# A change to a kernel

A Trainium2 kernel in raw Bass. Each change is traced through the code before it is run; then its result is given, and at the end why.

## The inputs

From the reference program:

~~~python
kernel_name = 'mk_seq_postln_d2_jaxref_r8_0b02cb'
~~~

The reference program's inputs, by name, type and shape:

~~~text
L0_attn_x: float32 [32, 256, 128]
L0_attn_W_in: float32 [256, 128]
L0_attn_conv_w: float32 [128, 4]
L0_attn_conv_b: float32 [128]
L0_attn_W_dt: float32 [128, 128]
L0_attn_b_dt: float32 [128]
L0_attn_A_log: float32 [128, 16]
L0_attn_Bp: float32 [128, 16]
L0_attn_Cp: float32 [128, 16]
L0_attn_Dp: float32 [128]
L0_attn_W_out: float32 [128, 128]
L0_ffn_w1_w: float32 [512, 128]
L0_ffn_w1_s: float32 [512]
L0_ffn_w2_w: float32 [512, 128]
L0_ffn_w2_s: float32 [512]
L0_ffn_h1_w: float32 [512, 512]
L0_ffn_h1_s: float32 [512]
L0_ffn_h2_w: float32 [512, 512]
L0_ffn_h2_s: float32 [512]
L0_ffn_w3_w: float32 [128, 512]
L0_ffn_w3_s: float32 [128]
L1_attn_Wq: float32 [128, 1024]
L1_attn_Wk: float32 [128, 1024]
L1_attn_Wv: float32 [128, 1024]
L1_attn_W_pre_th: float32 [16, 16]
L1_attn_W_post_th: float32 [16, 16]
L1_attn_mem_k: float32 [16, 4, 64]
L1_attn_mem_v: float32 [16, 4, 64]
L1_attn_head_scale_params: float32 [1, 16, 1, 1]
L1_attn_Wg: float32 [128, 1024]
L1_attn_bg: float32 [1024]
L1_attn_Wo: float32 [1024, 128]
L1_ffn_w1_w: float32 [512, 128]
L1_ffn_w1_s: float32 [512]
L1_ffn_w2_w: float32 [512, 128]
L1_ffn_w2_s: float32 [512]
L1_ffn_h1_w: float32 [512, 512]
L1_ffn_h1_s: float32 [512]
L1_ffn_h2_w: float32 [512, 512]
L1_ffn_h2_s: float32 [512]
L1_ffn_w3_w: float32 [128, 512]
L1_ffn_w3_s: float32 [128]
~~~

## The kernel

This version passes the check below. Parts that the changes do not touch are left out, as marked.

~~~python
from contextlib import ExitStack
import numpy as np
import concourse.bass as bass
from concourse import mybir
F32 = mybir.dt.float32
ALU = mybir.AluOpType
ACT = mybir.ActivationFunctionType
P = 128
SEQS, SEQ = 32, 256
STATES, TAPS = 16, 4
HID = 512
HC = HID // P
HEADS, DH, MEM, TOPK = 16, 64, 4, 64
INNER = HEADS * DH
IC = INNER // P
KEYS = MEM + SEQ
QG = P // HEADS
GROUPS = SEQ // QG
QK_SCALE = 10.0
LN_EPS = 1e-5
NORM_EPS = 1e-12
MASKED = float(np.finfo(np.float32).min)
HALF = GROUPS // 2
W_LO, W_HI = MEM + P, KEYS
def seen_by(group):
    return MEM + QG * (group + 1)
class Engine:
    def __init__(self, engine, sem):
        self.engine, self.sem, self.count, self.waited = engine, sem, 0, {}
    def wait(self, *marks):
        for sem, value in marks:
            if self.waited.get(sem.name, 0) < value:
                self.waited[sem.name] = value
                self.engine.wait_ge(sem, value)
    def do(self, step):
        self.count += 1
        step(self.engine).then_inc(self.sem, 1)
        return (self.sem, self.count)
    def quiet(self, step):
        step(self.engine)
class Dma:
    def __init__(self, sem):
        self.sem, self.count = sem, 0
    def start(self, queue, out, in_):
        self.count += 16
        queue.engine.dma_start(out, in_).then_inc(self.sem, 16)
        return (self.sem, self.count)
class Banks:
    def __init__(self, banks):
        self.banks, self.at, self.freed = banks, 0, [None] * len(banks)
    def take(self, engine):
        n = self.at % len(self.banks)
        self.at += 1
        if self.freed[n] == "open":
            raise AssertionError("a PSUM bank is taken before its reader is queued")
        if self.freed[n] is not None:
            engine.wait(self.freed[n])
        self.freed[n] = "open"
        return self.banks[n], n
    def free(self, n, mark):
        self.freed[n] = mark
DEBUG, TOT = True, {}
BLOCKED = "blocked"
def interleave(actors):
    live = [[gen, lag, per] for gen, per, lag in actors]
    stuck = set()
    while live:
        ready = [a for a in live if id(a) not in stuck]
        if not ready:
            raise AssertionError("every actor is blocked")
        a = min(ready, key=lambda a: a[1])
        said = next(a[0], "ended")
        if said == "ended":
            live.remove(a)
            stuck.clear()
        elif said == BLOCKED:
            stuck.add(id(a))
        else:
            a[1] += (1 if said is None else said) / a[2]
            stuck.clear()
            if DEBUG: TOT[a[0].__name__] = TOT.get(a[0].__name__, 0) + (1 if said is None else said)
def program(nc, d, out):
    with ExitStack() as ctx:
        n_sem = [0]
        def sem(name):
            n_sem[0] += 1
            return ctx.enter_context(nc.semaphore(name))
        def sb(name, shape, dt=F32, scope=ctx):
            return scope.enter_context(nc.sbuf_tensor(name, shape, dt))
        pe, act = Engine(nc.tensor, sem("pe_done")), Engine(nc.scalar, sem("act_done"))
        dve, pool = Engine(nc.vector, sem("dve_done")), Engine(nc.gpsimd, sem("pool_done"))
        sp = Engine(nc.sync, sem("sp_done"))
        bank = [ctx.enter_context(nc.psum_tensor(f"bank{i}", [P, 512], F32)) for i in range(8)]
        x_mid = nc.dram_tensor("x_mid", [P, SEQS * SEQ], F32).ap()
        def matmul(o, l, r, start=True, stop=True):
            return lambda e: e.matmul(o, l, r, start=start, stop=stop)
        weights = {0: Dma(sem("weights0_in")), 1: Dma(sem("weights1_in"))}
        def load(name, shape, scope=ctx, block=0):
            t = sb("w_" + name, shape, scope=scope)
            return t, weights[block].start(sp, t[:], d[name])
        ident, _ = load("ident", [P, P])
        meanmat, consts_in = load("meanmat", [P, P])
        eps = sb("eps", [P, 1])
        eps_set = pool.do(lambda e: e.memset(eps[:], LN_EPS))
        ln_cen = [sb(f"ln_cen{i}", [P, SEQ]) for i in range(2)]
        ln_sq = [sb(f"ln_sq{i}", [P, SEQ]) for i in range(2)]
        ln_sd = [sb(f"ln_sd{i}", [P, 2]) for i in range(2)]
        ln_rs = [sb(f"ln_rs{i}", [P, 2]) for i in range(2)]
        def layer_norm(r, r_ready, slot, banks, result, result_free=()):
            cen, sq, sd, rs = ln_cen[slot], ln_sq[slot], ln_sd[slot], ln_rs[slot]
            pe.wait(r_ready)
            mean, n = banks.take(pe)
            meaned = pe.do(matmul(mean[:, 0:SEQ], meanmat[:], r))
            yield
            dve.wait(meaned)
            centred = dve.do(lambda e: e.tensor_tensor(cen[:], r, mean[:, 0:SEQ], ALU.subtract))
            banks.free(n, centred)
            act.wait(centred)
            squared = act.do(lambda e: e.activation(sq[:], cen[:], ACT.Square))
            yield
            pe.wait(squared)
            var, n = banks.take(pe)
            for t in range(2):
                step = matmul(var[:, t:t + 1], sq[:, t * P:(t + 1) * P], meanmat[:, 0:1])
                varied = pe.do(step)
            yield
            act.wait(varied, eps_set)
            rooted = act.do(lambda e: e.activation(sd[:], var[:, 0:2], ACT.Sqrt, bias=eps[:, 0:1]))
            banks.free(n, rooted)
            dve.wait(rooted)
            inverted = dve.do(lambda e: e.reciprocal(rs[:], sd[:]))
            yield
            pe.wait(inverted)
            spread, n = banks.take(pe)
            for t in range(2):
                step = matmul(spread[:, t * P:(t + 1) * P], rs[:, t:t + 1].to_broadcast([P, P]), ident[:])
                spreaded = pe.do(step)
            yield
            dve.wait(spreaded, *result_free)
            normed = dve.do(lambda e: e.tensor_tensor(result, cen[:], spread[:, 0:SEQ], ALU.mult))
            banks.free(n, normed)
            return normed
        def load_ffn(b, scope):
            w, block = {}, int(b[1])
            w["w1"], _ = load(f"{b}w1", [P, HID], scope, block)
            w["w2"], _ = load(f"{b}w2", [P, HID], scope, block)
            for k in ("h1", "h2"):
                w[k], _ = load(b + k, [P, HC, HID], scope, block)
            w["w3"], _ = load(f"{b}w3", [P, HC, P], scope, block)
            w["s"], w["in"] = load(f"{b}s", [P, 4 * HC + 1], scope, block)
            return w
        def ffn(w, h, x, x_ready, banks, r_free, r):
# ... lines 153 to 181 left out
            for k, layer, dst in ((2, "h1", h["b"]), (3, "h2", h["a"])):
                pe.wait(ready)
                for m2 in range(HC // 2):
                    o, n = banks.take(pe)
                    for m in range(2):
# ... lines 187 to 193 left out
                        yield
                    act.wait(made)
                    for m in range(2):
                        ready = act.do(lambda e, m=m: e.activation(dst[:, 2 * m2 + m, :], o[:, m * SEQ:(m + 1) * SEQ],
# ... lines 198 to 200 left out
                src = dst
            pe.wait(ready)
            o, n = banks.take(pe)
            for c in range(HC):
# ... lines 205 to 209 left out
            yield
            dve.wait(made, *r_free)
            added = dve.do(lambda e: e.scalar_tensor_tensor(out=r, in0=o[:, 0:SEQ], scalar=w["s"][:, 4 * HC:4 * HC + 1],
                                                            in1=x, op0=ALU.mult, op1=ALU.add))
            banks.free(n, added)
            return added
        with ExitStack() as blk:
# ... lines 217 to 249 left out
            NX = 3
# ... lines 251 to 257 left out
            ND = 4
# ... lines 259 to 261 left out
            r0 = sb0("r0", [P, SEQ])
            x_a = [sb0(f"x_a{i}", [P, SEQ]) for i in range(2)]
            r1 = sb0("r1", [P, SEQ])
            x_b = [sb0(f"x_b{i}", [P, SEQ]) for i in range(2)]
            out_slot = [Dma(sem(f"mid_out{i}")) for i in range(2)]
            h0 = {"act": sb0("h_act", [P, 2, SEQ]), "a": sb0("h_a", [P, HC, SEQ]), "b": sb0("h_b", [P, HC, SEQ]), "free": ()}
            pads = [pool.do(lambda e, t=t: e.memset(t[:, 0:4], 0.0)) for t in x_in]
            front_banks, scan_banks, ffn_banks = Banks(bank[0:2]), Banks(bank[2:5]), Banks(bank[5:8])
            front_banks.free(0, conv_ready)
            m = {}
            def mixer_front():
                for b in range(SEQS):
                    i = b % NX
                    xt = x_in[i]
                    if b >= NX:
                        while ("x_used", b - NX) not in m:
                            yield BLOCKED
                        sp.wait(m["x_used", b - NX])
                    loaded = x_slot[i].start(sp, xt[:, 4:], d["xT"][:, b * SEQ:(b + 1) * SEQ])
                    pe.wait(loaded, conv_ready, pads[i], w0_in)
                    conv, cn = front_banks.take(pe)
                    for k in range(TAPS):
                        step = matmul(conv[:, 0:SEQ], w_conv[:, k, :], xt[:, 1 + k:1 + k + SEQ], start=k == 0, stop=k == TAPS - 1)
                        if k < TAPS - 1:
                            pe.quiet(step)
                        else:
                            conved = pe.do(step)
                    resed = pe.do(matmul(conv[:, SEQ:2 * SEQ], w_res[:], xt[:, 4:]))
                    yield
                    act.wait(resed)
                    if b >= NX:
                        while ("y_gated", b - NX) not in m:
                            yield BLOCKED
                        act.wait(m["y_gated", b - NX])
                    xc_made = act.do(lambda e: e.activation(xc[i][:], conv[:, 0:SEQ], ACT.Silu, bias=conv_b))
                    m["sres", b] = act.do(lambda e: e.activation(sres[i][:], conv[:, SEQ:2 * SEQ], ACT.Silu))
                    front_banks.free(cn, m["sres", b])
                    yield
                    pe.wait(xc_made)
                    dt, dn = front_banks.take(pe)
                    dted = pe.do(matmul(dt[:, 0:SEQ], w_dt[:], xc[i][:]))
                    yield
                    va, e_, u, lu, rl = sp_t
                    act.wait(dted)
                    if b:
                        act.wait(m["delta", b - 1])
                    absed = act.do(lambda e: e.activation(va[:], dt[:, 0:SEQ], ACT.Abs, bias=b_dt))
                    act.wait(absed)
                    exped = act.do(lambda e: e.activation(e_[:], va[:], ACT.Exp, scale=-1.0))
                    dve.wait(absed)
                    relued = dve.do(lambda e: e.tensor_scalar(rl[:], dt[:, 0:SEQ], b_dt, 0.0, ALU.add, ALU.max))
                    yield
                    dve.wait(exped)
                    front_banks.free(dn, relued)
                    u_made = dve.do(lambda e: e.tensor_scalar(u[:], e_[:], 1.0, None, ALU.add))
                    act.wait(u_made)
                    logged = act.do(lambda e: e.activation(lu[:], u[:], ACT.Ln))
                    dve.wait(u_made)
                    erred = dve.do(lambda e: e.scalar_tensor_tensor(out=va[:], in0=u[:], scalar=1.0, in1=e_[:],
                                                                    op0=ALU.subtract, op1=ALU.subtract))
                    dve.wait(erred, relued)
                    part = dve.do(lambda e: e.tensor_tensor(rl[:], rl[:], va[:], ALU.subtract))
                    yield
                    dve.wait(part, logged)
                    m["delta", b] = dve.do(lambda e: e.tensor_tensor(delta[i][:], rl[:], lu[:], ALU.add))
                    dve.wait(m["delta", b], xc_made)
                    m["dx", b] = dve.do(lambda e: e.tensor_tensor(dx[i][:], delta[i][:], xc[i][:], ALU.mult))
                    m["xc", b] = xc_made
                    yield
            scanned_by = [None] * ND
            summed_by = [None] * ND
            def scan():
                k = 0
                for b in range(SEQS):
                    i = b % NX
                    while ("dx", b) not in m:
                        yield BLOCKED
                    y, yn = scan_banks.take(pe)
                    pe.wait(m["xc", b], mix_ready)
                    pe.quiet(matmul(y[:, 0:SEQ], mix_d[:, STATES, :], xc[i][:], start=True, stop=False))
                    scans = []
                    for s in range(STATES + 1):
                        if s < STATES:
                            j = k % ND
                            act.wait(m["delta", b], a_ready, *([scanned_by[j]] if scanned_by[j] else []))
                            decayed = act.do(lambda e, s=s, j=j: e.activation(dA[j][:], delta[i][:], ACT.Exp, scale=neg_a[:, s:s + 1]))
                            dve.wait(decayed, m["dx", b], *([summed_by[j]] if summed_by[j] else []))
                            scanned = dve.do(lambda e, j=j: e.tensor_tensor_scan(hs[j][:], dA[j][:], dx[i][:], 0.0, ALU.mult, ALU.add))
                            scanned_by[j] = scanned
                            scans.append((j, scanned))
                            k += 1
                        if s >= 1:
                            j, scanned = scans[s - 1]
                            pe.wait(scanned)
                            summed = pe.do(matmul(y[:, 0:SEQ], mix_d[:, s - 1, :], hs[j][:], start=False, stop=s == STATES))
                            summed_by[j] = summed
                        if s % 2:
                            yield
                    dve.wait(summed, m["sres", b])
                    gated = dve.do(lambda e: e.tensor_tensor(z[:], y[:, 0:SEQ], sres[i][:], ALU.mult))
                    m["y_gated", b] = gated
                    scan_banks.free(yn, gated)
                    yield
                    pe.wait(gated)
                    o, n = scan_banks.take(pe)
                    projected = pe.do(matmul(o[:, 0:SEQ], w_out[:], z[:]))
                    yield
                    dve.wait(projected)
                    added = dve.do(lambda e: e.tensor_tensor(r0[:], o[:, 0:SEQ], x_in[i][:, 4:], ALU.add))
                    scan_banks.free(n, added)
                    m["x_used", b] = added
                    free = ()
                    if b >= 2:
                        while ("x_a_used", b - 2) not in m:
                            yield BLOCKED
                        free = (m["x_a_used", b - 2],)
                    m["x_a", b] = yield from layer_norm(r0[:], added, 0, scan_banks, x_a[b % 2][:], free)
                    yield
            def ffn0():
                for b in range(SEQS):
                    while ("x_a", b) not in m:
                        yield BLOCKED
                    added = yield from ffn(w0, h0, x_a[b % 2][:], m["x_a", b], ffn_banks, (), r1[:])
                    m["x_a_used", b] = added
                    free = (m["mid", b - 2],) if b >= 2 else ()
                    normed = yield from layer_norm(r1[:], added, 1, ffn_banks, x_b[b % 2][:], free)
                    sp.wait(normed)
                    m["mid", b] = out_slot[b % 2].start(sp, x_mid[:, b * SEQ:(b + 1) * SEQ], x_b[b % 2][:])
                    yield
            interleave([(mixer_front(), 6, -1), (scan(), 16, 0), (ffn0(), 25, 1)])
            block0_stored = [m["mid", SEQS - 2], m["mid", SEQS - 1]]
            block0_ended = [(x.sem, x.count) for x in (pe, act, dve, pool)]
        for engine in (sp, pe, act, dve, pool):
            engine.wait(*block0_ended, *block0_stored)
        with ExitStack() as blk:
            sb1 = lambda name, shape: sb(name, shape, scope=blk)
            wq, _ = load("wq", [P, INNER], blk, 1)
            wk, _ = load("wk", [P, INNER], blk, 1)
            wv, _ = load("wv", [P, INNER], blk, 1)
            wg, _ = load("wg", [P, INNER], blk, 1)
            wo, _ = load("wo", [P, IC, P], blk, 1)
            esel, _ = load("esel", [P, IC, HEADS], blk, 1)
            mask, _ = load("mask", [P, QG], blk, 1)
            hv, _ = load("hv", [P, 2 * IC], blk, 1)
            mk, _ = load("mk", [HEADS * MEM, 2 * DH], blk, 1)
            w1 = load_ffn("f1", blk)
# ... lines 408 to 411 left out
            post_zero = pool.do(lambda e: e.memset(post[:], 0.0))
            sp.wait(pre_zero, post_zero)
            mixes = Dma(sem("mixes_in"))
            for q in range(QG):
# ... lines 416 to 418 left out
            LO = HALF * W_LO
            T8 = sb1("T8", [P, LO + HALF * W_HI + 4 * (W_HI + QG)])
            def row(g):
                return g * W_LO if g < HALF else LO + (g - HALF) * W_HI
            def scores(g, a=0, z=None):
                z = seen_by(g) if z is None else z
                return T8[:, row(g) + a:row(g) + z]
            SN = sb1("SN", [P, HEADS, KEYS])
# ... lines 427 to 433 left out
            V = sb1("V", [P, 3, INNER])
# ... lines 435 to 439 left out
            NXB = 3
            xb = [sb1(f"xb{i}", [P, MEM + SEQ]) for i in range(NXB)]
            x_slot = [Dma(sem(f"xb{i}")) for i in range(NXB)]
            NE = 4
            E = [sb1(f"E{i}", [P, KEYS]) for i in range(NE)]
            W = [sb1(f"W{i}", [P, KEYS]) for i in range(2)]
# ... lines 446 to 462 left out
            KM = HEADS * MEM
# ... lines 464 to 474 left out
            dve.wait(mkr)
            mkr = dve.do(lambda e: e.tensor_scalar(sq[1][0:KM, 0:P], mk[:], rk[0:KM, 3:4], None, ALU.mult))
            pe.wait(mkr)
            mkr = pe.do(lambda e: e.transpose(bank[0][:, 0:KM], sq[1][0:KM, 0:P], ident[0:KM, 0:KM]))
            dve.wait(mkr)
            for half in range(2):
                rows = slice(half * DH, (half + 1) * DH)
                src = bank[0][rows, 0:KM].rearrange("p (c two m) -> p c two m", two=2, m=MEM)[:, :, half, :]
                memk_ready = dve.do(lambda e, rows=rows, src=src: e.tensor_copy(kT[rows, :, 0:MEM], src))
            hh = sb1("hh", [P, 2 * IC])
            halved = dve.do(lambda e: e.tensor_scalar(hh[:], hv[:], 0.5, None, ALU.mult))
            dve.wait(halved)
            for c in range(IC):
                wo_ready = dve.do(lambda e, c=c: e.tensor_scalar(wo[:, c, :], wo[:, c, :], hh[:, c:c + 1], None, ALU.mult))
            banksA, banksD, banksT, banksC = Banks(bank[0:2]), Banks(bank[2:4]), Banks(bank[4:6]), Banks(bank[6:8])
            banksA.free(0, memk_ready)
            m = {}
            def once(key):
                while key not in m:
                    yield BLOCKED
                return m[key]
            def attention_front():
                for b in range(SEQS):
                    x = xb[b % NXB]
                    if b >= NXB:
                        sp.wait((yield from once(("x_used", b - NXB))))
                    loaded = x_slot[b % NXB].start(sp, x[:, MEM:], x_mid[:, b * SEQ:(b + 1) * SEQ])
                    pe.wait(loaded, w1_in, *zeroed)
                    q_sums, qsn = None, None
                    act.wait(zeroed[1])
                    for c2 in range(IC // 2):
                        o, n = banksA.take(pe)
                        for c in range(2):
                            at = (2 * c2 + c) * P
                            made = pe.do(matmul(o[:, c * SEQ:(c + 1) * SEQ], wq[:, at:at + P], x[:, MEM:]))
                        yield
                        s = sq[c2 % 2]
                        act.wait(made, *m.get(("sq_used", c2 % 2), ()))
                        squared = act.do(lambda e: e.activation(s[:], o[:], ACT.Square))
                        if b and c2 == 0:
                            act.wait(m["s_made", b - 1])
                        for half in range(2):
                            rows = slice(half * DH, (half + 1) * DH)
# ... lines 518 to 550 left out
                    for t in range(2):
                        norm = rk[:, t * HEADS:(t + 1) * HEADS]
                        halves = []
                        for f in range(2):
                            o, n = banksA.take(pe)
                            made = pe.do(matmul(o[:], x[:, MEM + t * P:MEM + (t + 1) * P], wk[:, f * 512:(f + 1) * 512]))
                            s = sq[f]
                            act.wait(made, *m.get(("sq_used", f), ()))
                            squared = act.do(lambda e, s=s, o=o: e.activation(s[:], o[:], ACT.Square))
                            yield
# ... lines 561 to 584 left out
                        for c4 in range(2):
# ... lines 586 to 591 left out
                            if b:
                                act.wait(m["s_made", b - 1])
                            k_ready = act.do(lambda e, o=o, c4=c4, t=t: e.activation(
                                kT[:, 4 * c4:4 * c4 + 4, MEM + t * P:MEM + (t + 1) * P],
# ... lines 596 to 599 left out
                    for blk_q in range(2):
# ... lines 601 to 603 left out
                        for h0_ in range(0, HEADS, per):
                            hs_ = range(h0_, min(h0_ + per, HEADS))
                            o, n = banksA.take(pe)
                            for j, h in enumerate(hs_):
                                made = pe.do(matmul(o[:, j * width:(j + 1) * width], qz[:, h, blk_q * P:(blk_q + 1) * P],
                                                    kT[:, h // 2, 0:width]))
                            act.wait(made, rq_ready)
                            if h0_ == 0 and ("sn_sent", b, blk_q) != ("sn_sent", 0, 0):
                                act.wait(*m["sn_sent"])
# ... lines 613 to 619 left out
                        if blk_q == 1:
                            m["s_made", b] = made
                        sp.wait(evac)
                        m["sn_sent"] = []
                        queued = []
                        for step in range(HALF + 2):
                            if step < HALF:
                                g = blk_q * HALF + step
                                if b:
                                    sp.wait((yield from once(("mixed_back", b - 1, g))))
                                elif g == 0:
                                    sp.wait(zeroed[0])
                                slot = group_slot[g % 8]
                                sp.wait(*m.get(("slot_read", g % 8), ()))
                                sent = slot.start(sp, scores(g), SN[step * QG:(step + 1) * QG, :, 0:seen_by(g)])
                                m["sn_sent"].append(sent)
                                queued.append((g, sent))
                            if step >= 2:
                                g, sent = queued[step - 2]
                                pe.wait(sent, mixes_in)
                                o, n = banksD.take(pe)
                                mixed = pe.do(matmul(o[:, 0:seen_by(g)], pre[:], scores(g)))
                                m["slot_read", g % 8] = (mixed,)
                                act.wait(mixed)
                                stored = act.do(lambda e, o=o, g=g: e.activation(scores(g), o[:, 0:seen_by(g)], ACT.Copy))
                                banksD.free(n, stored)
                                if g % 4 == 3:
                                    g0 = g - 3
                                    stride = (W_LO if g < HALF else W_HI) + QG
                                    at = row(g0) + seen_by(g0) - QG
                                    tri = T8[:, at:at + 4 * stride].rearrange("p (g x) -> p g x", x=stride)[:, :, 0:QG]
                                    dve.wait(stored)
                                    masked = dve.do(lambda e, tri=tri: e.tensor_tensor(
                                        tri, tri, mask[:].unsqueeze(1).to_broadcast([P, 4, QG]), ALU.add))
                                    for k in range(4):
                                        m["scores", b, g0 + k] = masked
                            yield
            def top_k():
                e_used = [None] * NE
                w_used = [None] * 2
                for b in range(SEQS):
                    def rank(g, k_top, b=b):
                        n_keys, s, first, j = seen_by(g), scores(g), top[k_top], g % NE
                        if b:
                            dve.wait(m["peak_read", b - 1])
                        dve.wait(m["scores", b, g])
                        best = dve.do(lambda e: e.max(first[:], s))
                        yield
                        dve.wait(best)
                        peaked = dve.do(lambda e: e.tensor_scalar(peak[:, g:g + 1], first[:, 0:1], -1.0, None, ALU.mult))
                        yield
                        if n_keys <= TOPK:
                            act.wait(peaked)
                            summed = act.do(lambda e: e.activation(s, s, ACT.Exp, bias=peak[:, g:g + 1],
                                                                   accum_out=total[:, g:g + 1]))
                        else:
                            act.wait(peaked, *([e_used[j]] if e_used[j] else []))
                            exped = act.do(lambda e: e.activation(E[j][:, 0:n_keys], s, ACT.Exp, bias=peak[:, g:g + 1]))
                            below = n_keys - TOPK + 1
                            turn = below < TOPK
                            nth = below if turn else TOPK
                            base = s
                            if turn:
                                nt = neg[g % 2]
                                pool.wait(m["scores", b, g], *([w_used[g % 2]] if w_used[g % 2] else []))
                                turned = pool.do(lambda e: e.tensor_scalar(nt[:, 0:n_keys], s, -1.0, 1.0, ALU.mult, ALU.mult))
                                base = nt[:, 0:n_keys]
                                dve.wait(turned, peaked)
                                best = dve.do(lambda e: e.max(first[:], base))
                                yield
                            work = W[g % 2][:, 0:n_keys]
                            src = base
                            for _ in range((nth - 1) // 8):
                                dve.wait(best)
                                cut = dve.do(lambda e: e.match_replace(work, first[:], src, MASKED))
                                yield
                                dve.wait(cut)
                                best = dve.do(lambda e: e.max(first[:], work))
                                src = work
                                yield
                            at = (nth - 1) % 8
                            dve.wait(best, exped)
                            summed = dve.do(lambda e: e.scalar_tensor_tensor(
                                out=s, in0=base, scalar=first[:, at:at + 1], in1=E[j][:, 0:n_keys],
                                op0=ALU.is_le if turn else ALU.is_ge, op1=ALU.mult, accum_out=total[:, g:g + 1]))
                            e_used[j] = summed
                            w_used[g % 2] = summed
                            yield
                        dve.wait(summed)
                        m["peak_read", b] = summed
                        m["share", b, g] = dve.do(lambda e: e.reciprocal(share[:, g:g + 1], total[:, g:g + 1]))
                    for g in range(0, GROUPS, 2):
                        for k in (g, g + 1):
                            yield from once(("scores", b, k))
                        pair = [rank(g, 0), rank(g + 1, 1)]
                        while pair:
                            pair = [r for r in pair if next(r, "ended") != "ended"]
                            yield 2 * (seen_by(g) + 90) / 1000
            def mix_turned():
                p_used = [None] * NE
                for b in range(SEQS):
                    def mix_back(g, ready, b=b):
                        j = g % NE
                        pool.wait(ready, *([p_used[j]] if p_used[j] else []))
                        scaled = pool.do(lambda e: e.tensor_scalar(posts[j][:], post[:], share[:, g:g + 1], 1.0, ALU.mult, ALU.mult))
                        pe.wait(scaled, mixes_in)
                        if g % 4 == 0:
                            m["at0"] = banksT.take(pe)
                        o0, n0 = m["at0"]
                        turned = pe.do(matmul(o0[:, (g % 4) * P:(g % 4 + 1) * P], scores(g, 0, P), posts[j][:]))
                        if g >= HALF:
                            if g % 4 == 0:
                                m["at1"] = banksT.take(pe)
                            o1, n1 = m["at1"]
                            turned = pe.do(matmul(o1[:, (g % 4) * P:(g % 4 + 1) * P], scores(g, P, 2 * P), posts[j][:]))
                        if g in (HALF - 1, GROUPS - 1):
                            o, n = banksD.take(pe)
                            a = P if g == HALF - 1 else 2 * P
                            turned = pe.do(matmul(o[0:MEM, 0:P], scores(g, a, a + MEM), posts[j][:]))
                            dst = AT1[0:MEM, :, 0:QG] if g == HALF - 1 else AT2[:]
                            src = o[0:MEM, 0:P].rearrange("p (q h) -> p h q", h=HEADS)
                            act.wait(turned)
                            if b:
                                act.wait(m["at_read", b - 1])
                            banksD.free(n, act.do(lambda e: e.activation(dst, src, ACT.Copy)))
                        m["mixed_back", b, g] = turned
                        p_used[j] = turned
                        return turned
                    def drain(g, turned, b=b):
                        if g % 4 != 3:
                            return
                        act.wait(turned)
                        if b:
                            act.wait(m["at_read", b - 1])
                        o0, n0 = m["at0"]
                        q0 = (g - 3) * QG
                        src = o0[:].rearrange("p (q h) -> p h q", h=HEADS)
                        done = act.do(lambda e: e.activation(AT0[:, :, q0:q0 + 4 * QG], src, ACT.Copy))
                        banksT.free(n0, done)
                        if g >= HALF:
                            o1, n1 = m["at1"]
                            q1 = q0 - (HALF - 1) * QG
                            src1 = o1[:].rearrange("p (q h) -> p h q", h=HEADS)
                            done = act.do(lambda e: e.activation(AT1[:, :, q1:q1 + 4 * QG], src1, ACT.Copy))
                            banksT.free(n1, done)
                        if g == GROUPS - 1:
                            m["at", b] = done
                    turned = {}
                    for g in range(GROUPS + 1):
                        if g % 4 == 0 and g:
                            if b:
                                yield from once(("at_read", b - 1))
                            drain(g - 1, turned[g - 1])
                        if g < GROUPS:
                            yield from once(("share", b, g))
                            turned[g] = mix_back(g, m["share", b, g])
                        yield
            def attention_back():
                for b in range(SEQS):
                    x = xb[b % NXB]
                    yield from once(("s_made", b))
                    for t, size in ((0, P), (1, P), (2, MEM)):
                        for f in range(2):
                            o, n = banksC.take(pe)
                            made = pe.do(matmul(o[0:size, :], x[:, t * P:t * P + size], wv[:, f * 512:(f + 1) * 512]))
                            yield
                            act.wait(made)
                            if b:
                                act.wait(m["at_read", b - 1])
                            v_made = act.do(lambda e, o=o, t=t, f=f, size=size: e.activation(
                                V[0:size, t, f * 512:(f + 1) * 512], o[0:size, :], ACT.Copy))
                            banksC.free(n, v_made)
                            yield
                        if t == 0:
                            sp.wait(v_made)
                            memv_ready = memv_slot.start(sp, V[0:MEM, 0, :], d["mem_v"])
                    for c2 in range(IC // 2):
                        o, n = banksC.take(pe)
                        for c in range(2):
                            at = (2 * c2 + c) * P
                            made = pe.do(matmul(o[:, c * SEQ:(c + 1) * SEQ], wg[:, at:at + P], x[:, MEM:]))
                        yield
                        act.wait(made, halved)
                        if b:
                            act.wait(m["ctx_read", b - 1])
                        for c in range(2):
                            cc = 2 * c2 + c
                            gate_ready = act.do(lambda e, o=o, c=c, cc=cc: e.activation(
                                gate[:, cc, :], o[:, c * SEQ:(c + 1) * SEQ], ACT.Tanh, bias=hh[:, IC + cc:IC + cc + 1], scale=0.5))
                        banksC.free(n, gate_ready)
                        yield
                    at_ready = yield from once(("at", b))
                    pe.wait(at_ready, v_made, memv_ready)
                    for c2 in range(IC // 2):
                        o, n = banksC.take(pe)
                        for c in range(2):
                            for half in range(2):
                                cc = 2 * c2 + c
                                h = 2 * cc + half
                                out_ = o[half * DH:(half + 1) * DH, c * SEQ:(c + 1) * SEQ]
                                cols = slice(h * DH, (h + 1) * DH)
                                pe.quiet(matmul(out_, V[:, 0, cols], AT0[:, h, :], start=True, stop=False))
                                pe.quiet(matmul(out_[:, SEQ - N1:SEQ], V[:, 1, cols], AT1[:, h, :], start=False, stop=False))
                                made = pe.do(matmul(out_[:, SEQ - QG:SEQ], V[0:MEM, 2, cols], AT2[:, h, :], start=False, stop=True))
                        m["at_read", b] = made
                        yield
                        dve.wait(made, gate_ready)
                        view = gate[:, 2 * c2:2 * c2 + 2, :].rearrange("p c t -> p (c t)")
                        gated = dve.do(lambda e, o=o, view=view: e.scalar_tensor_tensor(
                            out=view, in0=view, scalar=1.0, in1=o[:], op0=ALU.add, op1=ALU.mult))
                        banksC.free(n, gated)
                        yield
                    pe.wait(gated, wo_ready)
                    o, n = banksC.take(pe)
                    for c in range(IC):
                        step = matmul(o[:, 0:SEQ], wo[:, c, :], gate[:, c, :], start=c == 0, stop=c == IC - 1)
                        if c < IC - 1:
                            pe.quiet(step)
                        else:
                            made = pe.do(step)
                    m["ctx_read", b] = made
                    yield
                    dve.wait(made)
                    added = dve.do(lambda e, o=o: e.tensor_tensor(r2[:], o[:, 0:SEQ], x[:, MEM:], ALU.add))
                    banksC.free(n, added)
                    m["x_used", b] = added
                    x_c_ready = yield from layer_norm(r2[:], added, 0, banksC, x_c[:])
                    yield
                    added = yield from ffn(w1, h1, x_c[:], x_c_ready, banksC, (), r3[:])
                    free = (m["y", b - 2],) if b >= 2 else ()
                    normed = yield from layer_norm(r3[:], added, 1, banksC, x_d[b % 2][:], free)
                    sp.wait(normed)
                    m["y", b] = y_slot[b % 2].start(sp, out[:, b * SEQ:(b + 1) * SEQ], x_d[b % 2][:])
                    yield
            interleave([(attention_front(), 85, -1), (top_k(), 115, 0), (mix_turned(), 33, 0), (attention_back(), 60, 0.6)])
            sp.wait(m["y", SEQS - 2], m["y", SEQS - 1])
def lay_out(i):
    a = {}
    as_is = lambda x: np.ascontiguousarray(np.asarray(x))
    a["xT"] = as_is(np.asarray(i["L0_attn_x"]).reshape(SEQS * SEQ, P).T)
    w_in = np.asarray(i["L0_attn_W_in"])
    a["w_in"], a["w_resT"] = as_is(w_in[:P]), as_is(w_in[P:].T)
    a["w_dtT"], a["w_outT"] = as_is(np.asarray(i["L0_attn_W_dt"]).T), as_is(np.asarray(i["L0_attn_W_out"]).T)
    col = lambda n: np.asarray(i[n]).reshape(-1, 1)
    a["vec"] = np.concatenate([np.asarray(i["L0_attn_conv_w"]), col("L0_attn_conv_b"), col("L0_attn_b_dt"), col("L0_attn_Dp")], 1)
    a["ssm"] = np.concatenate([np.asarray(i[f"L0_attn_{n}"]) for n in ("A_log", "Bp", "Cp")], 1)
    by_chunk = lambda x: np.asarray(x).reshape(-1, P).T
    for b in (0, 1):
        f = lambda n: np.asarray(i[f"L{b}_ffn_{n}"])
        a[f"f{b}w1"], a[f"f{b}w2"] = as_is(f("w1_w").T), as_is(f("w2_w").T)
        for n in ("h1", "h2"):
            a[f"f{b}{n}"] = as_is(f(n + "_w").T.reshape(HC, P, HID).transpose(1, 0, 2))
        a[f"f{b}w3"] = as_is(f("w3_w").T.reshape(HC, P, P).transpose(1, 0, 2))
        a[f"f{b}s"] = np.concatenate([by_chunk(f(n + "_s")) for n in ("w1", "w2", "h1", "h2", "w3")], 1)
    g = lambda n: np.asarray(i[f"L1_attn_{n}"])
    for n in ("q", "k", "v", "g"):
        a["w" + n] = as_is(g("W" + n))
    a["wo"] = as_is(g("Wo").reshape(IC, P, P).transpose(1, 0, 2))
    a["preT"], a["postT"] = as_is(g("W_pre_th").T), as_is(g("W_post_th").T)
    mk = g("mem_k").reshape(HEADS * MEM, DH)
    a["mk"] = np.concatenate([mk, mk], 1)
    a["mem_v"] = as_is(g("mem_v").transpose(1, 0, 2).reshape(MEM, INNER))
    scale = np.broadcast_to(g("head_scale_params").reshape(HEADS, 1), (HEADS, DH))
    a["hv"] = np.concatenate([by_chunk(as_is(scale)), by_chunk(g("bg"))], 1)
    a["ident"] = np.eye(P, dtype=np.float32)
    a["meanmat"] = np.full((P, P), 1.0 / P, np.float32)
    esel = np.zeros((P, IC, HEADS), np.float32)
    for c in range(IC):
        esel[:DH, c, 2 * c] = 1.0
        esel[DH:, c, 2 * c + 1] = 1.0
    a["esel"] = esel
    query = np.arange(P)[:, None] // HEADS
    a["mask"] = np.where(np.arange(QG)[None, :] > query, np.float32(MASKED), np.float32(0.0)).astype(np.float32)
    return {n: np.ascontiguousarray(x) for n, x in a.items()}
def kernel(**inputs):
    import concourse.bacc as bacc
    from concourse.bass_utils import run_bass_kernel_spmd
    nc = bacc.Bacc("TRN2", target_bir_lowering=False, num_devices=1)
    arrays = lay_out(inputs)
    d = {n: nc.dram_tensor("in_" + n, a.shape, mybir.dt.from_np(a.dtype), kind="ExternalInput").ap()
         for n, a in arrays.items()}
    out = nc.dram_tensor("out_y", [P, SEQS * SEQ], F32, kind="ExternalOutput").ap()
    program(nc, d, out)
    r = run_bass_kernel_spmd(nc, [{"in_" + n: a for n, a in arrays.items()}], core_ids=[0])
    y = np.asarray(r.results[0]["out_y"])
    return np.ascontiguousarray(y.T).reshape(SEQS, SEQ, P)
~~~

## The check

Each version is built for the chip and then run in the instruction-level simulator with its race detector on. The run must end, and the outputs must be finite and agree with the reference within bounds. A version can fail by a data race, a semaphore race, a deadlock, NaN or inf, wrong values, a read of memory that it has not written, or a refusal by the build. The simulator fills memory that was never written with NaN and refuses most reads of bytes that still belong to an earlier tile.

## Change 1, to the kernel above

~~~diff
--- before.py
+++ after.py
@@ -24,26 +24,36 @@
 W_LO, W_HI = MEM + P, KEYS
 def seen_by(group):
     return MEM + QG * (group + 1)
+class Plan:
+    done = {}
+    latest = 0.0
 class Engine:
-    def __init__(self, engine, sem):
+    def __init__(self, engine, sem, fixed, column):
         self.engine, self.sem, self.count, self.waited = engine, sem, 0, {}
+        self.fixed, self.column, self.clock = fixed, column, 0.0
     def wait(self, *marks):
         for sem, value in marks:
             if self.waited.get(sem.name, 0) < value:
                 self.waited[sem.name] = value
                 self.engine.wait_ge(sem, value)
-    def do(self, step):
+                self.clock = max(self.clock, Plan.done[sem.name, value])
+    def do(self, step, columns=SEQ):
         self.count += 1
         step(self.engine).then_inc(self.sem, 1)
+        self.clock += self.fixed + self.column * columns
+        Plan.done[self.sem.name, self.count] = Plan.latest = self.clock
         return (self.sem, self.count)
-    def quiet(self, step):
+    def quiet(self, step, columns=SEQ):
         step(self.engine)
+        self.clock += self.fixed + self.column * columns
 class Dma:
     def __init__(self, sem):
         self.sem, self.count = sem, 0
     def start(self, queue, out, in_):
         self.count += 16
         queue.engine.dma_start(out, in_).then_inc(self.sem, 16)
+        queue.clock += 0.1
+        Plan.done[self.sem.name, self.count] = queue.clock + 2.0
         return (self.sem, self.count)
 class Banks:
     def __init__(self, banks):
@@ -59,26 +69,31 @@
         return self.banks[n], n
     def free(self, n, mark):
         self.freed[n] = mark
-DEBUG, TOT = True, {}
 BLOCKED = "blocked"
 def interleave(actors):
-    live = [[gen, lag, per] for gen, per, lag in actors]
-    stuck = set()
+    live = [[gen, 0.0] for gen in actors]
+    stuck = []
     while live:
-        ready = [a for a in live if id(a) not in stuck]
+        ready = [a for a in live if a[0] not in stuck]
         if not ready:
             raise AssertionError("every actor is blocked")
         a = min(ready, key=lambda a: a[1])
+        Plan.latest = 0.0
         said = next(a[0], "ended")
+        if said == BLOCKED:
+            stuck.append(a[0])
+            continue
+        stuck = []
         if said == "ended":
             live.remove(a)
-            stuck.clear()
-        elif said == BLOCKED:
-            stuck.add(id(a))
         else:
-            a[1] += (1 if said is None else said) / a[2]
-            stuck.clear()
-            if DEBUG: TOT[a[0].__name__] = TOT.get(a[0].__name__, 0) + (1 if said is None else said)
+            a[1] = max(a[1], Plan.latest, said or 0.0)
+def once(marks, key):
+    while key not in marks:
+        yield BLOCKED
+    sem, value = marks[key]
+    yield Plan.done[sem.name, value]
+    return marks[key]
 def program(nc, d, out):
     with ExitStack() as ctx:
         n_sem = [0]
@@ -87,9 +102,9 @@
             return ctx.enter_context(nc.semaphore(name))
         def sb(name, shape, dt=F32, scope=ctx):
             return scope.enter_context(nc.sbuf_tensor(name, shape, dt))
-        pe, act = Engine(nc.tensor, sem("pe_done")), Engine(nc.scalar, sem("act_done"))
-        dve, pool = Engine(nc.vector, sem("dve_done")), Engine(nc.gpsimd, sem("pool_done"))
-        sp = Engine(nc.sync, sem("sp_done"))
+        pe, act = Engine(nc.tensor, sem("pe_done"), 0.0, 0.0017), Engine(nc.scalar, sem("act_done"), 0.2, 0.00083)
+        dve, pool = Engine(nc.vector, sem("dve_done"), 0.1, 0.00104), Engine(nc.gpsimd, sem("pool_done"), 0.1, 0.002)
+        sp = Engine(nc.sync, sem("sp_done"), 0.1, 0.0)
         bank = [ctx.enter_context(nc.psum_tensor(f"bank{i}", [P, 512], F32)) for i in range(8)]
         x_mid = nc.dram_tensor("x_mid", [P, SEQS * SEQ], F32).ap()
         def matmul(o, l, r, start=True, stop=True):
@@ -274,8 +289,7 @@
                     i = b % NX
                     xt = x_in[i]
                     if b >= NX:
-                        while ("x_used", b - NX) not in m:
-                            yield BLOCKED
+                        yield from once(m, ("x_used", b - NX))
                         sp.wait(m["x_used", b - NX])
                     loaded = x_slot[i].start(sp, xt[:, 4:], d["xT"][:, b * SEQ:(b + 1) * SEQ])
                     pe.wait(loaded, conv_ready, pads[i], w0_in)
@@ -290,8 +304,7 @@
                     yield
                     act.wait(resed)
                     if b >= NX:
-                        while ("y_gated", b - NX) not in m:
-                            yield BLOCKED
+                        yield from once(m, ("y_gated", b - NX))
                         act.wait(m["y_gated", b - NX])
                     xc_made = act.do(lambda e: e.activation(xc[i][:], conv[:, 0:SEQ], ACT.Silu, bias=conv_b))
                     m["sres", b] = act.do(lambda e: e.activation(sres[i][:], conv[:, SEQ:2 * SEQ], ACT.Silu))
@@ -334,8 +347,7 @@
                 k = 0
                 for b in range(SEQS):
                     i = b % NX
-                    while ("dx", b) not in m:
-                        yield BLOCKED
+                    yield from once(m, ("dx", b))
                     y, yn = scan_banks.take(pe)
                     pe.wait(m["xc", b], mix_ready)
                     pe.quiet(matmul(y[:, 0:SEQ], mix_d[:, STATES, :], xc[i][:], start=True, stop=False))
@@ -372,15 +384,13 @@
                     m["x_used", b] = added
                     free = ()
                     if b >= 2:
-                        while ("x_a_used", b - 2) not in m:
-                            yield BLOCKED
+                        yield from once(m, ("x_a_used", b - 2))
                         free = (m["x_a_used", b - 2],)
                     m["x_a", b] = yield from layer_norm(r0[:], added, 0, scan_banks, x_a[b % 2][:], free)
                     yield
             def ffn0():
                 for b in range(SEQS):
-                    while ("x_a", b) not in m:
-                        yield BLOCKED
+                    yield from once(m, ("x_a", b))
                     added = yield from ffn(w0, h0, x_a[b % 2][:], m["x_a", b], ffn_banks, (), r1[:])
                     m["x_a_used", b] = added
                     free = (m["mid", b - 2],) if b >= 2 else ()
@@ -388,7 +398,7 @@
                     sp.wait(normed)
                     m["mid", b] = out_slot[b % 2].start(sp, x_mid[:, b * SEQ:(b + 1) * SEQ], x_b[b % 2][:])
                     yield
-            interleave([(mixer_front(), 6, -1), (scan(), 16, 0), (ffn0(), 25, 1)])
+            interleave([mixer_front(), scan(), ffn0()])
             block0_stored = [m["mid", SEQS - 2], m["mid", SEQS - 1]]
             block0_ended = [(x.sem, x.count) for x in (pe, act, dve, pool)]
         for engine in (sp, pe, act, dve, pool):
@@ -489,15 +499,11 @@
             banksA, banksD, banksT, banksC = Banks(bank[0:2]), Banks(bank[2:4]), Banks(bank[4:6]), Banks(bank[6:8])
             banksA.free(0, memk_ready)
             m = {}
-            def once(key):
-                while key not in m:
-                    yield BLOCKED
-                return m[key]
             def attention_front():
                 for b in range(SEQS):
                     x = xb[b % NXB]
                     if b >= NXB:
-                        sp.wait((yield from once(("x_used", b - NXB))))
+                        sp.wait((yield from once(m, ("x_used", b - NXB))))
                     loaded = x_slot[b % NXB].start(sp, x[:, MEM:], x_mid[:, b * SEQ:(b + 1) * SEQ])
                     pe.wait(loaded, w1_in, *zeroed)
                     q_sums, qsn = None, None
@@ -626,7 +632,7 @@
                             if step < HALF:
                                 g = blk_q * HALF + step
                                 if b:
-                                    sp.wait((yield from once(("mixed_back", b - 1, g))))
+                                    sp.wait((yield from once(m, ("mixed_back", b - 1, g))))
                                 elif g == 0:
                                     sp.wait(zeroed[0])
                                 slot = group_slot[g % 8]
@@ -654,6 +660,7 @@
                                     for k in range(4):
                                         m["scores", b, g0 + k] = masked
                             yield
+                    yield
             def top_k():
                 e_used = [None] * NE
                 w_used = [None] * 2
@@ -710,11 +717,12 @@
                         m["share", b, g] = dve.do(lambda e: e.reciprocal(share[:, g:g + 1], total[:, g:g + 1]))
                     for g in range(0, GROUPS, 2):
                         for k in (g, g + 1):
-                            yield from once(("scores", b, k))
+                            yield from once(m, ("scores", b, k))
                         pair = [rank(g, 0), rank(g + 1, 1)]
                         while pair:
                             pair = [r for r in pair if next(r, "ended") != "ended"]
-                            yield 2 * (seen_by(g) + 90) / 1000
+                            yield
+                    yield
             def mix_turned():
                 p_used = [None] * NE
                 for b in range(SEQS):
@@ -768,16 +776,17 @@
                     for g in range(GROUPS + 1):
                         if g % 4 == 0 and g:
                             if b:
-                                yield from once(("at_read", b - 1))
+                                yield from once(m, ("at_read", b - 1))
                             drain(g - 1, turned[g - 1])
                         if g < GROUPS:
-                            yield from once(("share", b, g))
+                            yield from once(m, ("share", b, g))
                             turned[g] = mix_back(g, m["share", b, g])
                         yield
+                    yield
             def attention_back():
                 for b in range(SEQS):
                     x = xb[b % NXB]
-                    yield from once(("s_made", b))
+                    yield from once(m, ("s_made", b))
                     for t, size in ((0, P), (1, P), (2, MEM)):
                         for f in range(2):
                             o, n = banksC.take(pe)
@@ -808,7 +817,7 @@
                                 gate[:, cc, :], o[:, c * SEQ:(c + 1) * SEQ], ACT.Tanh, bias=hh[:, IC + cc:IC + cc + 1], scale=0.5))
                         banksC.free(n, gate_ready)
                         yield
-                    at_ready = yield from once(("at", b))
+                    at_ready = yield from once(m, ("at", b))
                     pe.wait(at_ready, v_made, memv_ready)
                     for c2 in range(IC // 2):
                         o, n = banksC.take(pe)
@@ -851,7 +860,7 @@
                     sp.wait(normed)
                     m["y", b] = y_slot[b % 2].start(sp, out[:, b * SEQ:(b + 1) * SEQ], x_d[b % 2][:])
                     yield
-            interleave([(attention_front(), 85, -1), (top_k(), 115, 0), (mix_turned(), 33, 0), (attention_back(), 60, 0.6)])
+            interleave([top_k(), attention_front(), mix_turned(), attention_back()])
             sp.wait(m["y", SEQS - 2], m["y", SEQS - 1])
 def lay_out(i):
     a = {}
~~~

### Trace

1. The hunks in order.
   - `Plan`: two class attributes holding planned finish times.
   - `Engine`, `Dma`: clocks; `wait` reads `Plan.done[sem.name, value]`; `do`, `quiet` and `start` advance clocks. The `wait_ge` and `then_inc` calls are unchanged.
   - `interleave`: actors are chosen by planned time instead of paced lag; ties go to list order.
   - `once(marks, key)`: now global; it yields the planned time even when the key is present.
   - Engine constructors get costs.
   - Block 0: four `while ... BLOCKED` loops become `once`, on `x_used`, `y_gated`, `dx`, `x_a_used` and `x_a`.
   - Block 1: `once` gains `m`, there are extra `yield`s per sequence, and the actor order becomes `top_k, attention_front, mix_turned, attention_back`.
   No buffer, bank or shape changes; the emission order does.

2. Can `Plan.done[sem.name, value]` miss? `do` stores `(name, count)` for each count, and `start` stores each multiple of 16. Visible waits use marks returned by those two, or `(x.sem, x.count)` in `block0_ended`, whose four engines have all done work. The key is written before the mark is returned. Lines left out, and partly `ffn`, are not judged.

3. Could the new order deadlock? A wait can only name a mark already returned, so its producer was emitted earlier. By induction over emission order no cycle of queues forms. At build time, blocked actors leave `stuck` whenever another yields anything but `BLOCKED`, and keys are set before those yields.

4. Can a bank be found "open"? `banksD` is the bank set shared by two actors. For the scores, the front goes from `take` through `mixed`, `stored` to `free` with no yield, and so does `mix_back`. `banksT` belongs to `mix_turned`: at g=4, `drain(3)` frees `at0` before `mix_back(4)` takes again. `banksA`, `banksC` and the block 0 sets each have one actor. Closed for these takes.

5. Block 0 sharing. `x_in[i]` at b=3 is reloaded after sp waits `x_used` 0. `xc` and `sres` at b=3 wait for `y_gated` 0. `delta[i]` b=3 is written after `logged`, whose ACT queue has passed that same `y_gated` wait. `x_a[0]` at b=2 takes `x_a_used` 0 through `result_free`. `hs[j]` waits `summed_by[j]`. These are explicit marks, independent of emission pace; `ln_*` slot 0 is the scan's and slot 1 is ffn0's.

6. Block 1, the scores. `scores(g)` for b is overwritten by a DMA after sp waits `mixed_back` b-1,g; that PE mark follows the pool read of `share`. The next `share[:, g]` write follows `masked`, which follows `stored`, `mixed`, `sent`. `E[j]` and `neg` use `e_used` and `w_used`. These close on data marks.

7. Next: keys set more than once. `m["at_read", b] = made` stands inside `for c2 in range(IC // 2)`, so it is set four times, at c2=0,1,2,3. `once(m, ("at_read", b - 1))` is released by the first. `drain` then does `act.wait(m["at_read", b - 1])`, which takes whatever mark the dictionary holds at emission. Is c2=3 always emitted before that?

8. What each reads and writes. At c2, PE reads `AT0[:, h, :]` for h = 4*c2 to 4*c2+3; c2=3 reads heads 12 to 15, all 256 columns. `drain(3)` of the next b writes `AT0[:, :, 0:32]` for all 16 heads. If it is emitted after c2=0, 1 or 2, its ACT wait covers only those matmuls. The later PE group waits `at_ready` of the old b, plus bank marks; none of them orders it against the new ACT copy.

9. The old pacing. `attention_back` had rate 60 and lag 0.6: V takes 12 yields and gates 8, so the loop begins near 0.6+20/60=0.93 and its eight yields end near 1.07. `mix_turned` finished 33 yields at 1.0 and reached the next g=4 near 1+4/33=1.12. The four groups were therefore emitted first, by a margin lying only in those numbers. The change removes them.

10. The new pacing, b=0 to b=1. Let Ts be the plan time of `share` 0,31. `mix_back(30)`, `mix_back(31)` and `drain(31)` put `at` 0 at about Ta=Ts+5. Meanwhile `top_k` takes groups 0 to 3 of b=1, with 12, 20, 28, 36 keys, all at most 64, so there is no replacement loop. A pair is two `max`, two `peak`, two ACT and two reciprocals at 0.37 or 0.41: about 2.3, so both pairs end near Ts+4.6. Their scores need only `mixed_back` 0,0 to 0,3, long emitted. `mix_turned` thus has its four shares at about Ta.

11. The back loop: each c2 emits 12 matmuls at 0.0017*256=0.435, or 5.2; four take 21. Emission of c2=3 comes after three groups and their gated steps, near Ta+17 or later. `mix_turned` needs four steps, each a pool operation and one 0.435 matmul. Does the shared PE clock slow it enough to lag c2=3?

12. Roughly: g=0 at Ta gives its time Ta+1.05; c2=0 takes PE to 6.3; g=1 ends at 6.7; c2=1 to 11.9; g=2 at 12.4; c2=2 to 17.6; g=3 at 18.0. The back's third `gated` finishes at the DVE clock plus 0.37, at least 17.96, and `top_k` keeps the DVE busy, which tends to push it past 18.0. So `drain(3)` often goes first; the estimate is close for one sequence, not a proof. Any trip where g=0 or g=1 advances one more step makes it clear.

13. The other case: `mix_turned` already blocked at g=4 when c2=0 is emitted. It is released, yields that mark's time, and ties with the back; `mix_turned` stands earlier in the list, so `drain(3)` is emitted at once. Thirty-one transitions offer this hazard, and one suffices.

14. Does any other ordering save it? `drain`'s ACT copy waits `turned` (PE, g=3). Where `turned` was emitted after a given c2 group, that group is covered, since the Trainium skill states that matmuls complete in program order. But c2=3, emitted after `drain`, is covered by nothing: ACT and PE are independent engines needing semaphores.

15. Weighing. The old overwritten-key pattern was safe by pace alone, and time-ordered emission no longer guarantees it. The first fault expected is an unordered ACT write of `AT0[:, :, 0:32]` against PE reads of heads 12 to 15 for the previous sequence, met by the race detector; wrong values would follow behind it. The remaining doubt is the close arithmetic of step 12. Forecast: data race.

Verdict before the run: it fails with a data race (chance of passing: 27 in 100).

### Result

The version failed with a data race.

~~~text
RaceCondition: Single-core race (core 0)
WRITE(AT0) without proper synchronization with prior op READ(AT0) which is PE instruction #11080, but this WRITE is only synchronized with PE instructions through #11077.
Prior Instruction I-64635 :  PE Matmult wait:S[dve_done]>=15469 out=[dt.float32@bank6_set:[[512, 64], [1, 256]]] in=[dt.float32@AT0_set+2048:[[4096, 128], [1, 256]], dt.float32@V_set+512:[[3072, 128], [1, 64]]] start_tensor_calc=True stop_tensor_calc=False tile_size=(128, 64) tile_position=(0, 0) 
Current Instruction I-64619 : ACT Activation wait:S[pe_done]>=8089 out=[dt.float32@AT0_set:[[4096, 128], [256, 16], [1, 32]]] in=[dt.float32@bank4_set:[[512, 128], [1, 16], [16, 32]], 0, 1, 0] func=ActivationFunctionType.Copy  update:S[act_done]++1
~~~

## Trying a fix

Steps 7 and 8 found this: drain(3)'s copy into AT0[:, :, 0:32] (bank4) took an early at_read mark. PE #11080 reads AT0+2048 with V+512, head 8 of c2=2, beyond the covered #11077. Publishing at_read once, after the loop, supplies the full mark.

~~~diff
--- before.py
+++ after.py
@@ -831,5 +831,4 @@
                                 pe.quiet(matmul(out_[:, SEQ - N1:SEQ], V[:, 1, cols], AT1[:, h, :], start=False, stop=False))
                                 made = pe.do(matmul(out_[:, SEQ - QG:SEQ], V[0:MEM, 2, cols], AT2[:, h, :], start=False, stop=True))
-                        m["at_read", b] = made
                         yield
                         dve.wait(made, gate_ready)
@@ -839,4 +838,5 @@
                         banksC.free(n, gated)
                         yield
+                    m["at_read", b] = made
                     pe.wait(gated, wo_ready)
                     o, n = banksC.take(pe)
~~~

The key now appears only when all four c2 groups are emitted, and made is then the PE mark of the last one, so every AT0, AT1 and AT2 read is covered for drain and mix_back. The back loop blocks on nothing of the next sequence, so no build deadlock follows. No other printed key is released to another actor before its final value. The remaining risk is a changed order exposing a hazard in left-out lines. Chance of passing: 88 in 100.

The patched version passed the check.

The run confirms that the message is gone and that no further fault shows under this check; the patched version was not run on a chip. The patch cures the fault: `drain` writes all 16 heads, so it needs all four groups. It keeps planned-time emission and gives up earlier emission of the drain, and of what `mix_turned` emits after it; the drain now also follows the last group's `gated` step.

## Why change 1 failed

The rule is that a key which releases another actor must not appear before the mark that this actor needs. A dictionary gives whatever mark it holds at emission, and a `wait_ge` once emitted is not raised when the key is set again.

The passing kernel has the same assignment. There the pacing numbers let all four groups be emitted first (likely, by the step 9 arithmetic).

A chip could give wrong values too (not run): the skill says engines run in parallel and synchronize only through semaphores, so the copy could overwrite AT0 before PE reads it.

The trace in hindsight. The forecast was right, and by the real cause. Steps 7 and 8 decided it.

Step 1 is false in "four `while ... BLOCKED` loops": five were replaced, for `x_used`, `y_gated`, `dx`, `x_a_used` and `x_a`. Step 15 missed the reported pair in "PE reads of heads 12 to 15 for the previous sequence": the message names head 8, in c2 = 2. Heads 12 to 15 would be uncovered by the same early mark, but no message names them.

Step 12 was an estimate for one sequence, and the result settles its doubt: the order does occur, with the drain ahead of c2 = 2. Step 2 left unseen lines unjudged; the patched version passed with them as they are. Step 10 is too narrow in "need only `mixed_back` 0,0 to 0,3": the front sets the scores keys of groups 0 to 3 at step 5, after `once` has also passed `mixed_back` 0,4 and 0,5, which does not change its conclusion.

To carry over. When a change replaces fixed pacing with another emission order, check every dictionary mark that a loop sets more than once: a waiter released by its first value must not need the last.
